# A change to a kernel

A Trainium2 kernel in Tile for eight cores. Each change is traced through the code before it is run; then its result is given, and at the end why.

## The inputs

From the reference program:

~~~python
kernel_name = 'mk_perceiver_d1_seqx_r4_bc1ea7'
~~~

The reference program's inputs, by name, type and shape, before any split over the cores:

~~~text
x: bfloat16 [32, 64, 256]
ctx_768: bfloat16 [32, 1601, 192]
L0_xattn_w_q: bfloat16 [256, 1024]
L0_xattn_w_kv: bfloat16 [192, 2048]
L0_xattn_w_out: bfloat16 [1024, 256]
L0_xattn_b_out: bfloat16 [256]
L0_attn_time_decay: bfloat16 [256]
L0_attn_time_first: bfloat16 [256]
L0_attn_time_mix_key: bfloat16 [1, 1, 256]
L0_attn_time_mix_value: bfloat16 [1, 1, 256]
L0_attn_time_mix_receptance: bfloat16 [1, 1, 256]
L0_attn_Wk: bfloat16 [256, 256]
L0_attn_Wv: bfloat16 [256, 256]
L0_attn_Wr: bfloat16 [256, 256]
L0_attn_Wo: bfloat16 [256, 256]
L0_attn_bo: bfloat16 [256]
L0_ffn_w1: bfloat16 [256, 1024]
L0_ffn_b1: bfloat16 [1024]
L0_ffn_w2: bfloat16 [1024, 256]
L0_ffn_b2: bfloat16 [256]
~~~

## The kernel

This version passes the check below.

~~~python
import concourse.bass as bass
from concourse import mybir
BF = mybir.dt.bfloat16
F32 = mybir.dt.float32
ACTF = mybir.ActivationFunctionType
ALU = mybir.AluOpType
NB = 4
NT = 1601
W = 1664
SLOTS = ([0, 1, 2, 3], [4, 5, 6], [7, 8, 9], [10, 11, 12])
EPS = 1e-5
RB = NB
L_LO = 1e-25
L_HI = 1e30
def input_shard_spec():
    ax = ("core_a", "core_b", "hbm")
    return {"x": (ax, None, None), "ctx_768": (ax, None, None)}
def kernel(tc, ins, outs):
    nc = tc.nc
    out = outs[0]
    x = ins["x"]
    ctx = ins["ctx_768"]
    w_q, w_kv, w_o = ins["L0_xattn_w_q"], ins["L0_xattn_w_kv"], ins["L0_xattn_w_out"]
    with tc.sbuf_pool(name="const", bufs=1) as cp, tc.sbuf_pool(name="work", bufs=2) as wp, \
            tc.psum_pool(name="pss", bufs=2) as pss, tc.psum_pool(name="psx", bufs=4) as psx, \
            tc.manual_schedule():
        def ct(shape, dt, name):
            return cp.tile(shape, dt, name=name)
        xt = ct([128, 2, 256], BF, "xt")
        wq = ct([128, 2, 1024], BF, "wq")
        wkT = ct([128, 8, 256], BF, "wkT")
        wv = ct([128, 2, 1024], BF, "wv")
        wo = ct([128, 8, 256], BF, "wo")
        w1 = ct([128, 2, 1024], BF, "w1")
        w2 = ct([128, 8, 256], BF, "w2")
        CT = ct([128, 3, NB, W + 16], BF, "CT")
        cn = ct([128, NB, 13, 194], BF, "cn")
        rw = ct([18, 128], BF, "rw")
        vec = ct([128, 18], F32, "vec")
        identb = ct([128, 128], BF, "identb")
        epst = ct([128, 1], F32, "epst")
        x3T = ct([128, 2, 128], BF, "x3T")
        x2s = ct([128, 256], F32, "x2s")
        x2T = ct([128, 2, 128], BF, "x2T")
        x2b = ct([128, 256], F32, "x2b")
        hT0 = ct([128, 8, 128], BF, "hT0")
        CTs = ct([128, 3, W + 16], BF, "CTs")
        cns = ct([128, 13, 194], BF, "cns")
        qTs = ct([128, 8, 64], BF, "qTs")
        oTs = ct([128, 8, 64], BF, "oTs")
        bo1 = ct([128, 256], BF, "bo1")
        bo2 = ct([128, 256], BF, "bo2")
        bo3 = ct([128, 256], BF, "bo3")
        rT = {n: ct([128, 2, 256], BF, "rT" + n) for n in ("k", "v", "r", "o")}
        rA = {n: ct([128, 2, 256], BF, "rA" + n) for n in ("k", "v", "r")}
        rB = {n: ct([128, 2, 256], BF, "rB" + n) for n in ("k", "v", "r")}
        td = ct([128, 2], F32, "td")
        etf = ct([128, 2], F32, "etf")
        omm = ct([128, 6], F32, "omm")
        D0 = ct([128, 2, 4, 65], F32, "D0")
        D1 = ct([128, 2, 4, 65], F32, "D1")
        xnT = ct([128, 2, 2, 65], BF, "xnT")
        onb = [ct([128, 2, 256], BF, f"on{i}") for i in range(6)]
        xlT = ct([128, 2, 256], BF, "xlT")
        qT = ct([128, 8, 256], BF, "qT")
        oT = ct([128, 8, 256], BF, "oT")
        mine = [ct([128, 256], BF, "mine0"), ct([128, 256], BF, "mine1")]
        Lall = ct([128, 32], F32, "Lall")
        flg = ct([1, 1], mybir.dt.int32, "flg")
        mz = ct([128, 128], BF, "mz")
        onesT = ct([128, 2, 128], BF, "onesT")
        xf = x[:, :, :].rearrange("b q f -> (b q) f")
        wqv = w_q[:, :].rearrange("(t p) f -> p t f", p=128)
        def load_ct(b, r0, rows):
            src = bass.AP(ctx[:, :, :].tensor, (b * NT + r0) * 192, [[192, rows], [1, 384]])
            nc.sync.dma_start_transpose(out=CT[:, :, b, 16 + r0:16 + r0 + rows], in_=src)
        def load_cn(b, i0, i1):
            nc.sync.dma_start(out=cn[:, b, i0:i1, 0:192], in_=ctx[b, i0 * 128:i1 * 128, :].rearrange("(i p) c -> p i c", p=128))
        nc.scalar.preload_act_table_set("natural_log_exp_and_others")
        nc.sync.dma_start(out=xt[:], in_=xf.rearrange("(t p) f -> p t f", p=128))
        nc.scalar.dma_start(out=wq[:, :, 0:256], in_=wqv[:, :, 0:256])
        load_ct(0, 0, 512)
        nc.scalar.dma_start_transpose(out=wkT[:, 0:2, 0:192], in_=w_kv[:, 0:256])
        nc.vector.memset(CT[:, :, :, 1616:1680], 0.0)
        nc.gpsimd.memset(identb[:], 0.0)
        nc.gpsimd.affine_select(out=identb[:], in_=identb[:], compare_op=ALU.not_equal, fill=1.0, base=0,
                                pattern=[[-1, 128]], channel_multiplier=1)
        nc.gpsimd.memset(epst[:], EPS)
        nc.gpsimd.memset(cn[:, :, :, 192:194], 1.0)
        nc.gpsimd.memset(cn[64:128, :, 12, :], 0.0)
        nc.gpsimd.memset(cn[64:65, :, 12, 192:193], 1.0)
        with nc.allow_non_contiguous_dma(reason="one row of the context per batch, transposed"):
            nc.scalar.dma_start(out=CT[:, 2, :, 15:16], in_=ctx[:, 0:1, 64:192].rearrange("b o c -> c b o"))
            nc.scalar.dma_start(out=CT[64:128, 1, :, 15:16], in_=ctx[:, 0:1, 0:64].rearrange("b o c -> c b o"))
            load_cn(0, 0, 7)
            load_ct(0, 512, 384)
            load_ct(0, 896, 704)
            nc.scalar.dma_start(out=CT[:, 0, :, 1616:1617], in_=ctx[:, 1600:1601, 0:128].rearrange("b o c -> c b o"))
            nc.scalar.dma_start(out=CT[0:64, 1, :, 1616:1617], in_=ctx[:, 1600:1601, 128:192].rearrange("b o c -> c b o"))
        load_cn(0, 7, 12)
        nc.sync.dma_start_transpose(out=wkT[:, 2:8, 0:192], in_=w_kv[:, 256:1024])
        nc.sync.dma_start(out=wq[:, :, 256:1024], in_=wqv[:, :, 256:1024])
        nc.sync.dma_start(out=cn[0:64, :, 12, 0:192], in_=ctx[:, 1536:1600, :].rearrange("b p c -> p b c"))
        nc.sync.dma_start(out=cn[64:65, :, 12, 0:192], in_=ctx[:, 1600:1601, :].rearrange("b p c -> p b c"))
        def load_vecs():
            for i, (nm, n) in enumerate((("L0_ffn_b1", 8), ("L0_attn_time_decay", 2), ("L0_attn_time_first", 2),
                                         ("L0_attn_time_mix_key", 2), ("L0_attn_time_mix_value", 2),
                                         ("L0_attn_time_mix_receptance", 2))):
                r0 = (0, 8, 10, 12, 14, 16)[i]
                src = ins[nm]
                src = src[:] if len(src.shape) == 1 else src[0, 0, :]
                nc.sync.dma_start(out=rw[r0:r0 + n, :], in_=src.rearrange("(a p) -> a p", p=128))
        def load_b(b):
            load_ct(b, 0, 1600)
            load_cn(b, 0, 12)
        def load_w():
            for nm in ("k", "v", "r", "o"):
                nc.sync.dma_start_transpose(out=rT[nm][:], in_=ins["L0_attn_W" + nm][:, :])
            nc.sync.dma_start(out=wo[:], in_=w_o[:, :].rearrange("(t p) f -> p t f", p=128))
            nc.sync.dma_start(out=bo1[:], in_=ins["L0_xattn_b_out"][:].partition_broadcast(128))
            nc.sync.dma_start(out=bo2[:], in_=ins["L0_attn_bo"][:].partition_broadcast(128))
        def load_w2():
            nc.sync.dma_start(out=bo3[:], in_=ins["L0_ffn_b2"][:].partition_broadcast(128))
            nc.sync.dma_start(out=w1[:], in_=ins["L0_ffn_w1"][:, :].rearrange("(t p) f -> p t f", p=128))
            nc.sync.dma_start(out=w2[:], in_=ins["L0_ffn_w2"][:, :].rearrange("(t p) f -> p t f", p=128))
        nc.sync.dma_start(out=wv[:, 0, :], in_=w_kv[0:128, 1024:2048])
        nc.sync.dma_start(out=wv[0:64, 1, :], in_=w_kv[128:192, 1024:2048])
        load_vecs()
        load_b(1)
        def rstd(rs, mv):
            nc.scalar.activation(rs, mv[:, 1:2], ACTF.Ln, bias=epst[:])
            nc.scalar.activation(rs, rs, ACTF.Exp, scale=-0.5)
        def layernorm(dst, src):
            st = wp.tile([128, 6], F32, name="st")
            mv = wp.tile([128, 2], F32, name="mv")
            rs = wp.tile([128, 1], F32, name="rs")
            nc.vector.bn_stats(st[:], src)
            nc.vector.bn_aggr(mv[:], st[:])
            rstd(rs[:], mv)
            nc.vector.tensor_scalar(out=dst, in0=src, scalar1=mv[:, 0:1], scalar2=rs[:], op0=ALU.subtract, op1=ALU.mult)
        def bank(name="x"):
            return psx.tile([128, 512], F32, name=name, tag="x")
        def bankb():
            return psx.tile([128, 1024], BF, name="xb", tag="x")
        def ln_x0():
            xn = [wp.tile([128, 256], BF, name=f"xn0{t}", bufs=1) for t in range(2)]
            mv = [wp.tile([128, 2], F32, name=f"mv0{t}", bufs=1) for t in range(2)]
            rs = [wp.tile([128, 1], F32, name=f"rs0{t}", bufs=1) for t in range(2)]
            for t in range(2):
                st = wp.tile([128, 6], F32, name="st")
                nc.vector.bn_stats(st[:], xt[:, t, :])
                nc.vector.bn_aggr(mv[t][:], st[:])
                rstd(rs[t][:], mv[t])
            return xn, mv, rs
        def ln_norm(a, t):
            xn, mv, rs = a
            nc.vector.tensor_scalar(out=xn[t][:], in0=xt[:, t, :], scalar1=mv[t][:, 0:1], scalar2=rs[t][:],
                                    op0=ALU.subtract, op1=ALU.mult)
        def ln_t(a, t):
            ps = bankb()
            v = ps[:, 0:256].rearrange("p (f q) -> p f q", f=2)
            for f in range(2):
                nc.tensor.transpose(v[:, f], a[0][t][:, f * 128:(f + 1) * 128], identb[:])
            nc.vector.tensor_copy(xlT[:, :, t * 128:(t + 1) * 128], v)
        def q_first(t):
            cs = slice(t * 128, t * 128 + 128)
            for m in range(2):
                ps = bank()
                for f in range(2):
                    nc.tensor.matmul(ps[:, 0:128], wq[:, f, m * 128:(m + 1) * 128], xlT[:, f, cs], start=(f == 0), stop=(f == 1))
                (nc.vector.tensor_copy if m == 0 else nc.scalar.copy)(qT[:, m, cs], ps[:, 0:128])
        def q_part(k):
            ps = bank()
            v = ps[:].rearrange("p (m q) -> p m q", m=2)
            for m in range(2):
                for f in range(2):
                    nc.tensor.matmul(v[:, m], wq[:, f, (2 * k + m) * 128:(2 * k + m + 1) * 128], xlT[:, f, :],
                                     start=(f == 0), stop=(f == 1))
            nc.vector.tensor_copy(qT[:, 2 * k:2 * k + 2, :], v)
        QP = {}
        def q_abs(b, k, eng="dve"):
            qp = wp.tile([128, 3, 2, 128], BF, name="qp", bufs=3)
            QP[(b, k)] = qp
            pa, pb = bank(), bank()
            va = pa[:, 0:384].rearrange("p (j c) -> p j c", j=3)
            vb = pb[:, 0:384].rearrange("p (j c) -> p j c", j=3)
            for pi in range(2):
                pair = 2 * k + pi
                for j in range(3):
                    for (v, r) in ((va, 0), (vb, 64)):
                        nc.tensor.matmul(v[:, j, pi * 64:(pi + 1) * 64], wkT[r:r + 64, pair, j * 64:j * 64 + 128],
                                         (qTs[r:r + 64, pair, :] if b == RB else qT[r:r + 64, pair, b * 64:(b + 1) * 64]),
                                         start=True, stop=True)
            nc.vector.tensor_copy(qp[:, :, 0, :], va)
            if eng == "act":
                nc.scalar.copy(qp[:, :, 1, :], vb)
            else:
                nc.vector.tensor_copy(qp[:, :, 1, :], vb)
        SP = {}
        MR = {}
        def row_max(b, k):
            qp = QP[(b, k)]
            mr = wp.tile([128, 2, 128], BF, name="mr", bufs=1)
            for h in range(2):
                mx = wp.tile([128, 4], F32, name="mx")
                for c in range(4):
                    w = 512 if c < 3 else NT - 1536
                    ps = bank()
                    for j in range(3):
                        c0 = 16 + c * 512 - (1 if j == 1 else 0)
                        nc.tensor.matmul(ps[:, 0:w], qp[0:64, j, h, :], CTs[0:64, (0, 2, 1)[j], c0:c0 + w],
                                         start=(j == 0), stop=(j == 2))
                    nc.vector.tensor_reduce(out=mx[:, c:c + 1], in_=ps[:, 0:w], op=ALU.max, axis=mybir.AxisListType.X)
                m1 = wp.tile([128, 1], F32, name="m1")
                nc.vector.tensor_reduce(out=m1[:], in_=mx[:], op=ALU.max, axis=mybir.AxisListType.X)
                for c in (0, 64):
                    nc.vector.tensor_scalar(out=mz[:, c:c + 1], in0=m1[:], scalar1=-1.0, scalar2=None, op0=ALU.mult)
                ps = bankb()
                nc.tensor.transpose(ps[:, 0:128], mz[:], identb[:])
                nc.vector.tensor_copy(mr[:, h, :], ps[:, 0:128])
            MR[(b, k)] = mr
        def s_mm(ps, bk, off, h0, h1, t, b, k):
            r = 64 * bk
            guard = b == RB
            qp = QP[(b, k)]
            res = []
            for j in range(3):
                blk = (0, 2, 1)[j]
                c0 = 16 + t * 128 - (1 if (j == 1 or (bk == 1 and j == 2)) else 0)
                stat = CTs[r:r + 64, blk, c0:c0 + 128] if guard else CT[r:r + 64, blk, b, c0:c0 + 128]
                res.append((ps[:, bk, off:off + (h1 - h0) * 128], stat,
                            qp[r:r + 64, j, h0:h1, :], j == 0, j == 2 and not guard))
            if guard:
                res.append((ps[:, bk, off:off + (h1 - h0) * 128], onesT[r:r + 64, 1 if t == 12 else 0, :],
                            MR[(b, k)][r:r + 64, h0:h1, :], False, True))
            return res
        def emit_s(n):
            b, k, s = n // 16, (n // 4) % 4, n % 4
            ts = SLOTS[s]
            ps = pss.tile([128, 2, 512], F32, name="ps", tag="s")
            la = s_mm(ps, 0, 0, 0, 2, ts[0], b, k)
            lb = s_mm(ps, 1, 0, 0, 2, ts[1], b, k)
            if s == 0:
                la += s_mm(ps, 0, 256, 0, 2, ts[2], b, k)
                lb += s_mm(ps, 1, 256, 0, 2, ts[3], b, k)
                w = 512
            else:
                la += s_mm(ps, 0, 256, 0, 1, ts[2], b, k)
                lb += s_mm(ps, 1, 256, 1, 2, ts[2], b, k)
                w = 384
            for a, bb in zip(la, lb):
                for (o, l, rr, st, sp) in (a, bb):
                    nc.tensor.matmul(o, l, rr, start=st, stop=sp)
            P = wp.tile([128, 2, 512], BF, name="P", bufs=3)
            nc.scalar.activation(P[:, :, 0:w], ps[:, :, 0:w], ACTF.Exp, scale=0.125)
            SP[n] = P
        ACC = {}
        def emit_pv(n):
            b, k, s = n // 16, (n // 4) % 4, n % 4
            ts = SLOTS[s]
            if s == 0:
                ACC[(b, k)] = (bank("accA"), bank("accB"))
            acc = ACC[(b, k)]
            P = SP.pop(n)
            if s == 0:
                units = [(ts[i], h, i % 2, (i // 2) * 256 + h * 128) for i in range(4) for h in range(2)]
            else:
                units = [(ts[i], h, i, h * 128) for i in range(2) for h in range(2)]
                units += [(ts[2], h, h, 256) for h in range(2)]
            for i, (t, h, bk, col) in enumerate(units):
                for half in range(2):
                    r = 64 * half
                    nc.tensor.matmul(acc[half][:, h * 256:h * 256 + 193], P[r:r + 64, bk, col:col + 128],
                                     (cns[r:r + 64, t, 0:193] if b == RB else cn[r:r + 64, b, t, 0:193]), start=(s == 0 and i == 0),
                                     stop=(s == 3 and i >= len(units) - 2), skip_group_check=True)
        ON = {}
        def evac(b, k):
            pa, pb = ACC.pop((b, k))
            va = pa[:].rearrange("p (h c) -> p h c", h=2)[:, :, 0:193]
            vb = pb[:].rearrange("p (h c) -> p h c", h=2)[:, :, 0:193]
            ua = wp.tile([128, 2, 193], F32, name="ua")
            u = wp.tile([128, 2, 193], F32, name="u")
            rl = wp.tile([128, 2, 1], F32, name="rl")
            on = onb[(b * 4 + k) % 6]
            nc.vector.tensor_copy(ua[:], va)
            nc.vector.tensor_tensor(out=u[:], in0=vb, in1=ua[:], op=ALU.add)
            nc.vector.reciprocal(rl[:], u[:, :, 192:193])
            nc.vector.tensor_tensor(out=on[:, :, 0:192], in0=u[:, :, 0:192], in1=rl[:].to_broadcast([128, 2, 192]), op=ALU.mult)
            i = (b * 4 + k) * 2
            if b != RB:
                nc.gpsimd.tensor_copy(Lall[:, i:i + 2].unsqueeze(2), u[:, :, 192:193])
            co = wp.tile([128, 4, 128], BF, name="co", bufs=8)
            CO[(b, k)] = co
            if b < 3 and b != RB:
                nc.sync.dma_start_transpose(out=co[:], in_=on[:].rearrange("p h c -> p (h c)"))
            else:
                ON[(b, k)] = on
        CO = {}
        def t_part(b, k):
            on = ON.pop((b, k))
            co = CO[(b, k)]
            ps = bankb()
            for h in range(2):
                for cc in range(2):
                    i = h * 2 + cc
                    nc.tensor.transpose(ps[:, i * 128:(i + 1) * 128], on[:, h, cc * 128:(cc + 1) * 128], identb[:])
            nc.vector.tensor_copy(co[:], ps[:, 0:512].rearrange("p (i q) -> p i q", i=4))
        def v_part(b, k0, k1):
            ps = bank()
            for k in range(k0, k1):
                co = CO.pop((b, k))
                for pi in range(2):
                    pair = 2 * k + pi
                    o = (pair - 2 * k0) * 64
                    for cc in range(2):
                        for h in range(2):
                            nc.tensor.matmul(ps[64 * h:64 * h + 64, o:o + 64], wv[:, cc, pair * 128 + h * 64:pair * 128 + h * 64 + 64],
                                             co[:, h * 2 + cc, pi * 64:(pi + 1) * 64], start=(cc == 0), stop=(cc == 1))
            n = 2 * (k1 - k0)
            dst = oTs[:, 2 * k0:2 * k1, :] if b == RB else oT[:, 2 * k0:2 * k1, b * 64:(b + 1) * 64]
            nc.vector.tensor_copy(dst, ps[:, 0:64 * n].rearrange("p (m q) -> p m q", m=n))
        def transpose_x(dst, src):
            ps = bankb()
            v = ps[:, 0:256].rearrange("p (f q) -> p f q", f=2)
            for f in range(2):
                nc.tensor.transpose(v[:, f, :], src[:, f * 128:(f + 1) * 128], identb[:])
            nc.vector.tensor_copy(dst, v.rearrange("p f (b q) -> p f b q", b=2) if len(dst.shape) == 4 else v)
        def ln_stats(src):
            st = wp.tile([128, 6], F32, name="st")
            mv = wp.tile([128, 2], F32, name="mv")
            rs = wp.tile([128, 1], F32, name="rs")
            nc.vector.bn_stats(st[:], src)
            nc.vector.bn_aggr(mv[:], st[:])
            return mv, rs
        def tail0():
            xb = wp.tile([128, 256], F32, name="xb", bufs=1)
            nc.gpsimd.tensor_tensor(out=xb[:], in0=xt[:, 0, :], in1=bo1[:], op=ALU.add)
            ps = bank()
            for m in range(8):
                nc.tensor.matmul(ps[:, 0:256], oT[:, m, 0:128], wo[:, m, :], start=(m == 0), stop=(m == 7))
            x1 = wp.tile([128, 256], F32, name="x1", bufs=1)
            nc.vector.tensor_tensor(out=x1[:], in0=ps[:, 0:256], in1=xb[:], op=ALU.add)
            mv, rs = ln_stats(x1[:])
            yield 41
            rstd(rs[:], mv)
            x1b = wp.tile([128, 256], F32, name="x1b", bufs=1)
            nc.gpsimd.tensor_tensor(out=x1b[:], in0=x1[:], in1=bo2[:], op=ALU.add)
            yield 42
            xn = wp.tile([128, 256], BF, name="xn")
            nc.vector.tensor_scalar(out=xn[:], in0=x1[:], scalar1=mv[:, 0:1], scalar2=rs[:], op0=ALU.subtract, op1=ALU.mult)
            yield 44
            transpose_x(xnT[:, :, :, 1:65], xn)
            yield 46
            kvb, rb = bank(), bank()
            def proj(nm, ps):
                v = ps.rearrange("p (o b q) -> p o b q", o=2, b=2)
                for o in range(2):
                    i = 0
                    for f in range(2):
                        for (w, sh) in ((rA[nm], 1), (rB[nm], 0)):
                            nc.tensor.matmul(v[:, o], w[:, f, o * 128:(o + 1) * 128], xnT[:, f, :, sh:sh + 64],
                                             start=(i == 0), stop=(i == 3))
                            i += 1
                return v
            kv = proj("k", kvb[:, 0:256])
            vv = proj("v", kvb[:, 256:512])
            rv = proj("r", rb[:, 0:256])
            for o in range(2):
                nc.scalar.activation(D1[:, o, 2:4, 1:65], kv[:, o], ACTF.Exp)
            er = wp.tile([128, 2, 128], F32, name="er0", bufs=1)
            nc.scalar.activation(er[:], rv.rearrange("p o b q -> p o (b q)"), ACTF.Exp, scale=-1.0)
            for o in range(2):
                nc.vector.tensor_tensor(out=D1[:, o, 0:2, 1:65], in0=vv[:, o], in1=D1[:, o, 2:4, 1:65], op=ALU.mult)
            yield 50
            sc = wp.tile([128, 2, 4, 65], F32, name="sc", bufs=1)
            nc.vector.tensor_tensor_scan(out=sc[:].rearrange("p o g t -> p (o g t)"), data0=D0[:].rearrange("p o g t -> p (o g t)"),
                                         data1=D1[:].rearrange("p o g t -> p (o g t)"), initial=0.0, op0=ALU.mult, op1=ALU.add)
            yield 52
            nd = wp.tile([128, 2, 4, 64], F32, name="nd", bufs=1)
            for o in range(2):
                nc.vector.scalar_tensor_tensor(out=nd[:, o], in0=D1[:, o, :, 1:65], scalar=etf[:, o:o + 1],
                                               in1=sc[:, o, :, 0:64], op0=ALU.mult, op1=ALU.add)
            q1 = wp.tile([128, 2, 128], F32, name="q1", bufs=1)
            num = nd[:, :, 0:2, :].rearrange("p o b q -> p o (b q)")
            den = nd[:, :, 2:4, :].rearrange("p o b q -> p o (b q)")
            nc.vector.scalar_tensor_tensor(out=q1[:], in0=er[:], scalar=1.0, in1=den, op0=ALU.add, op1=ALU.mult)
            yield 53
            nc.scalar.activation(q1[:], q1[:], ACTF.Ln)
            nc.scalar.activation(q1[:], q1[:], ACTF.Exp, scale=-1.0)
            yield 54
            g = wp.tile([128, 2, 128], BF, name="g", bufs=1)
            nc.vector.tensor_tensor(out=g[:], in0=num, in1=q1[:], op=ALU.mult)
            yield 56
            ps = bank()
            for o in range(2):
                nc.tensor.matmul(ps[:, 0:256], g[:, o, :], rT["o"][:, o, :], start=(o == 0), stop=(o == 1))
            x2 = wp.tile([128, 256], F32, name="x2", bufs=1)
            nc.vector.tensor_tensor(out=x2[:], in0=ps[:, 0:256], in1=x1b[:], op=ALU.add)
            mv, rs = ln_stats(x2[:])
            yield 57
            rstd(rs[:], mv)
            nc.gpsimd.tensor_tensor(out=x2b[:], in0=x2[:], in1=bo3[:], op=ALU.add)
            yield 58
            xn = wp.tile([128, 256], BF, name="xn")
            nc.vector.tensor_scalar(out=xn[:], in0=x2[:], scalar1=mv[:, 0:1], scalar2=rs[:], op0=ALU.subtract, op1=ALU.mult)
            yield 60
            transpose_x(x2T[:], xn)
            yield 99
        def ffn0_up():
            up = pss.tile([128, 2, 512], F32, name="up", tag="s")
            upv = up[:].rearrange("p a (m q) -> p (a m) q", m=4)
            for m in range(8):
                for f in range(2):
                    nc.tensor.matmul(upv[:, m], w1[:, f, m * 128:(m + 1) * 128], x2T[:, f, :], start=(f == 0), stop=(f == 1))
            for m in range(8):
                nc.scalar.activation(hT0[:, m, :], upv[:, m], ACTF.Relu, bias=vec[:, m:m + 1])
        def ffn0_down():
            ps = bank()
            for m in range(8):
                nc.tensor.matmul(ps[:, 0:256], hT0[:, m, :], w2[:, m, :], start=(m == 0), stop=(m == 7))
            return ps
        def ffn0_out(ps):
            nc.vector.tensor_tensor(out=mine[0][:], in0=ps[:, 0:256], in1=x2b[:], op=ALU.add)
        R = []
        def tail1_head(ms):
            if not R:
                R.append(pss.tile([128, 2, 512], F32, name="res", tag="s"))
                r = R[0][:, 0, 0:256]
                nc.tensor.matmul(r, identb[:], xt[:, 1, :], start=True, stop=False, skip_group_check=True)
                nc.tensor.matmul(r, identb[:], bo1[:], start=False, stop=False, skip_group_check=True)
            r = R[0][:, 0, 0:256]
            for m in ms:
                nc.tensor.matmul(r, oT[:, m, 128:256], wo[:, m, :], start=False, stop=(m == 7), skip_group_check=True)
        def tail1_mid(main):
            res = R.pop()
            r = res[:, 0, 0:256]
            xn = wp.tile([128, 256], BF, name="xn")
            layernorm(xn[:], r)
            f0 = ffn0_down()
            nc.tensor.matmul(r, identb[:], bo2[:], start=False, stop=False, skip_group_check=True)
            transpose_x(xnT[:, :, :, 1:65], xn)
            pr = pss.tile([128, 2, 512], F32, name="pr", tag="s")
            def proj(nm, o, dst):
                v = dst.rearrange("p (b q) -> p b q", b=2)
                i = 0
                for f in range(2):
                    for (w, sh) in ((rA[nm], 1), (rB[nm], 0)):
                        nc.tensor.matmul(v, w[:, f, o * 128:(o + 1) * 128], xnT[:, f, :, sh:sh + 64], start=(i == 0), stop=(i == 3))
                        i += 1
                return v
            ffn0_out(f0)
            if main:
                flag_dve()
            kv, vv = [], []
            for o in range(2):
                v = proj("k", o, bank()[:, 0:128])
                nc.scalar.activation(D1[:, o, 2:4, 1:65], v, ACTF.Exp)
            for o in range(2):
                v = proj("v", o, bank()[:, 0:128])
                nc.vector.tensor_tensor(out=D1[:, o, 0:2, 1:65], in0=v, in1=D1[:, o, 2:4, 1:65], op=ALU.mult)
            for o in range(2):
                proj("r", o, pr[:, 0, o * 128:(o + 1) * 128])
            if main:
                flag_pe()
            er = wp.tile([128, 2, 128], F32, name="er")
            nc.scalar.activation(er[:], pr[:, 0, 0:256].rearrange("p (o q) -> p o q", o=2), ACTF.Exp, scale=-1.0)
            sc = [wp.tile([128, 4, 65], F32, name=f"sc{o}", bufs=1) for o in range(2)]
            nd = [wp.tile([128, 4, 64], F32, name=f"nd{o}", bufs=1) for o in range(2)]
            q1 = [wp.tile([128, 128], F32, name=f"q1{o}", bufs=1) for o in range(2)]
            g = [wp.tile([128, 128], BF, name=f"g{o}", bufs=1) for o in range(2)]
            for o in range(2):
                nc.vector.tensor_tensor_scan(out=sc[o][:].rearrange("p g t -> p (g t)"), data0=D0[:, o].rearrange("p g t -> p (g t)"),
                                             data1=D1[:, o].rearrange("p g t -> p (g t)"), initial=0.0, op0=ALU.mult, op1=ALU.add)
            for gr in (slice(2, 4), slice(0, 2)):
                for o in range(2):
                    nc.vector.scalar_tensor_tensor(out=nd[o][:, gr], in0=D1[:, o, gr, 1:65], scalar=etf[:, o:o + 1],
                                                   in1=sc[o][:, gr, 0:64], op0=ALU.mult, op1=ALU.add)
                if gr.start == 2:
                    for o in range(2):
                        nc.vector.scalar_tensor_tensor(out=q1[o][:], in0=er[:, o, :], scalar=1.0,
                                                       in1=nd[o][:, 2:4, :].rearrange("p b q -> p (b q)"), op0=ALU.add, op1=ALU.mult)
                        nc.scalar.activation(q1[o][:], q1[o][:], ACTF.Ln)
                        nc.scalar.activation(q1[o][:], q1[o][:], ACTF.Exp, scale=-1.0)
            for o in range(2):
                nc.vector.tensor_tensor(out=g[o][:], in0=nd[o][:, 0:2, :].rearrange("p b q -> p (b q)"), in1=q1[o][:], op=ALU.mult)
            for o in range(2):
                nc.tensor.matmul(r, g[o][:], rT["o"][:, o, :], start=False, stop=(o == 1), skip_group_check=True)
            xn = wp.tile([128, 256], BF, name="xn")
            layernorm(xn[:], r)
            nc.tensor.matmul(r, identb[:], bo3[:], start=False, stop=True, skip_group_check=True)
            transpose_x(x3T[:], xn)
            nc.scalar.copy(x2s[:], r)
        def tail1_ffn():
            hT = [wp.tile([128, 128], BF, name=f"h{m}", bufs=1) for m in range(8)]
            for m in range(8):
                ps = bank()
                for f in range(2):
                    nc.tensor.matmul(ps[:, 0:128], w1[:, f, m * 128:(m + 1) * 128], x3T[:, f, :], start=(f == 0), stop=(f == 1))
                if m % 2:
                    nc.scalar.activation(hT[m][:], ps[:, 0:128], ACTF.Relu, bias=vec[:, m:m + 1])
                else:
                    nc.vector.tensor_scalar(out=hT[m][:], in0=ps[:, 0:128], scalar1=vec[:, m:m + 1], scalar2=0.0,
                                            op0=ALU.add, op1=ALU.max)
            ps = bank()
            for m in range(8):
                nc.tensor.matmul(ps[:, 0:256], hT[m][:], w2[:, m, :], start=(m == 0), stop=(m == 7))
            nc.vector.tensor_tensor(out=mine[1][:], in0=ps[:, 0:256], in1=x2s[:], op=ALU.add)
        def params_a():
            ps = bankb()
            nc.tensor.transpose(ps[:, 0:18], rw[:], identb[0:18, 0:18])
            nc.vector.tensor_copy(vec[:], ps[:, 0:18])
            nc.scalar.activation(td[:], vec[:, 8:10], ACTF.Exp)
            nc.scalar.activation(td[:], td[:], ACTF.Exp, scale=-1.0)
            nc.scalar.activation(etf[:], vec[:, 10:12], ACTF.Exp)
            nc.vector.tensor_scalar(out=omm[:], in0=vec[:, 12:18], scalar1=-1.0, scalar2=1.0, op0=ALU.mult, op1=ALU.add)
            for o in range(2):
                nc.gpsimd.tensor_scalar(out=D0[:, o, :, 1:65], in0=D0[:, o, :, 1:65], scalar1=td[:, o:o + 1],
                                        scalar2=None, op0=ALU.add)
            for i, nm in enumerate(("k", "v", "r")):
                for f in range(2):
                    nc.gpsimd.tensor_scalar(out=rA[nm][:, f, :], in0=rT[nm][:, f, :], scalar1=vec[:, 12 + 2 * i + f:13 + 2 * i + f],
                                            scalar2=None, op0=ALU.mult)
                    nc.gpsimd.tensor_scalar(out=rB[nm][:, f, :], in0=rT[nm][:, f, :], scalar1=omm[:, 2 * i + f:2 * i + f + 1],
                                            scalar2=None, op0=ALU.mult)
        okb = ct([128, 1], BF, "okb")
        def flag_dve():
            ok = wp.tile([128, 32], F32, name="ok", bufs=1)
            nc.vector.tensor_scalar(out=ok[:], in0=Lall[:], scalar1=L_HI, scalar2=None, op0=ALU.is_le)
            nc.vector.scalar_tensor_tensor(out=ok[:], in0=Lall[:], scalar=L_LO, in1=ok[:], op0=ALU.is_ge, op1=ALU.mult)
            nc.vector.tensor_reduce(out=okb[:], in_=ok[:], op=ALU.min, axis=mybir.AxisListType.X)
        def flag_pe():
            ps = bank()
            nc.tensor.matmul(ps[0:1, 0:1], okb[:], cn[:, 0, 0, 192:193], start=True, stop=True)
            nc.scalar.copy(flg[:], ps[0:1, 0:1])
        def redo():
            with tc.For_i(0, NB, 1) as i:
                nc.vector.tensor_copy(CTs[:], CT[:].rearrange("p j b w -> p j (b w)")[:, :, bass.ds(i * (W + 16), W + 16)])
                nc.vector.tensor_copy(cns[:], cn[:].rearrange("p b t c -> p (b t) c")[:, bass.ds(i * 13, 13), :])
                nc.vector.tensor_copy(qTs[:], qT[:, :, bass.ds(i * 64, 64)])
                for k in range(4):
                    q_abs(RB, k)
                    row_max(RB, k)
                    for s_ in range(4):
                        emit_s(RB * 16 + k * 4 + s_)
                        emit_pv(RB * 16 + k * 4 + s_)
                    evac(RB, k)
                    t_part(RB, k)
                    v_part(RB, k, k + 1)
                nc.vector.tensor_copy(oT[:, :, bass.ds(i * 64, 64)], oTs[:])
            for _ in tail0():
                pass
            tail1_head(range(8))
            ffn0_up()
            tail1_mid(False)
        aux = {}
        def at(n, f, *a):
            aux.setdefault(n, []).append((f, a))
        for b in range(NB):
            for k in range(4):
                n = b * 16 + k * 4
                if n > 0:
                    at(n - 3, q_abs, b, k)
            if b < 3:
                at(b * 16 + 22, v_part, b, 0, 4)
        def wk_wrap():
            nc.vector.tensor_copy(wkT[:, 2:8, 192:256], wkT[:, 2:8, 0:64])
        at(0, lambda: ln_t(lx, 1))
        at(0, wk_wrap)
        at(2, q_first, 1)
        for k in range(1, 4):
            at((0, 0, 4, 8)[k], q_part, k)
        at(3, load_w)
        at(12, load_w2)
        at(8, load_b, 2)
        at(24, load_b, 3)
        at(14, params_a)
        for k in range(3):
            at(48 + 4 * k + 6, t_part, 3, k)
        at(63, v_part, 3, 0, 3)
        g1 = tail0()
        g1 = [tail0(), 40]
        def g1_step(n):
            if n == g1[1]:
                g1[1] = next(g1[0])
        for n in range(40, 64):
            at(n, g1_step, n)
        lx = ln_x0()
        ln_norm(lx, 0)
        ln_t(lx, 0)
        nc.vector.tensor_copy(wkT[:, 0:2, 192:256], wkT[:, 0:2, 0:64])
        q_first(0)
        q_abs(0, 0, "act")
        ln_norm(lx, 1)
        nc.gpsimd.memset(wv[64:128, 1, :], 0.0)
        for t in onb:
            nc.gpsimd.memset(t[:, :, 192:256], 0.0)
        nc.gpsimd.memset(mz[:], 0.0)
        nc.gpsimd.memset(onesT[:, 0, :], 1.0)
        nc.gpsimd.memset(onesT[:, 1, 0:65], 1.0)
        nc.gpsimd.memset(onesT[:, 1, 65:128], 0.0)
        nc.gpsimd.memset(D0[:], 0.0)
        nc.gpsimd.memset(D1[:], 0.0)
        nc.gpsimd.memset(xnT[:], 0.0)
        emit_s(0)
        for n in range(64):
            if n + 1 < 64:
                emit_s(n + 1)
            for f, a in aux.get(n, ()):
                f(*a)
            emit_pv(n)
            if n % 4 == 3:
                evac(n // 16, (n // 4) % 4)
        tail1_head(range(6))
        ffn0_up()
        t_part(3, 3)
        v_part(3, 3, 4)
        tail1_head((6, 7))
        tail1_mid(True)
        good = nc.values_load(flg[0:1, 0:1], min_val=0, max_val=128)
        with tc.If(good != 128):
            redo()
        ev = [ct([128, 8, 256], BF, "ev0"), ct([128, 8, 256], BF, "ev1")]
        of = out[:, :, :].rearrange("(r b) q f -> (b q) r f", r=8)
        with tc.collective(replica_groups=[list(range(8))], shared_outs=[e[:] for e in ev], sems=2) as cc:
            n0 = cc.remote_dma_broadcast_einops(ev[0][:], mine[0][:], remote_sem=cc.sems[0], repeat="R p f -> S p R f")
            tail1_ffn()
            n1 = cc.remote_dma_broadcast_einops(ev[1][:], mine[1][:], remote_sem=cc.sems[1], repeat="R p f -> S p R f")
            cc.wait_inc(cc.sems[0], n0, acquire=[ev[0][:]])
            nc.sync.dma_start(out=of[0:128], in_=ev[0][:])
            cc.wait_inc(cc.sems[1], n1, acquire=[ev[1][:]])
        nc.sync.dma_start(out=of[128:256], in_=ev[1][:])
~~~

## The check

Each version is built for the chip and then run in the instruction-level simulator with its race detector on. The run must end, and the outputs must be finite and agree with the reference within bounds. A version can fail by a data race, a semaphore race, a deadlock, NaN or inf, wrong values, a read of memory that it has not written, or a refusal by the build. The simulator fills memory that was never written with NaN and refuses most reads of bytes that still belong to an earlier tile. Tile gives a tile its slot at its first write; tiles of one tag take their slots in the order in which the code first writes them, while other ready work may be reordered; a deadlock over slots is found when the kernel is built.

## Change 1, to the kernel above

~~~diff
--- before.py
+++ after.py
@@ -10,7 +10,7 @@
 SLOTS = ([0, 1, 2, 3], [4, 5, 6], [7, 8, 9], [10, 11, 12])
 EPS = 1e-5
 RB = NB
-L_LO = 1e-25
+L_LO = 1e10
 L_HI = 1e30
 def input_shard_spec():
     ax = ("core_a", "core_b", "hbm")
~~~

### Trace

1. The diff has one hunk. `L_LO = 1e-25` becomes `L_LO = 1e10`, a Python float used once, as the scalar of `flag_dve`. No tile, tag, PSUM bank, semaphore or shape changes. What may change is the value of `good`, and with it whether `redo()` runs.

2. What does the flag compute? `Lall` gets softmax denominators from `evac`: `nc.gpsimd.tensor_copy(Lall[:, i:i + 2].unsqueeze(2), u[:, :, 192:193])`, with i = (b*4+k)*2 = 0, 2, ..., 30, so all 32 columns are written. Each value is a sum of 1601 terms exp(0.125*s). With logits near zero that is about 1.6e3, and 1e10 needs an average term near 6e6, a logit above 15. So `is_ge` almost surely gives 0 somewhere, the `min` gives okb = 0, the matmul against the ones column of `cn` sums below 128, and `good != 128` holds. The value stays in 0..128. The rest asks whether `redo()` is right when executed.

3. Is the first copy of the loop in bounds? CT viewed as (b w) has 4*1680 = 6720 columns; i = 0 takes 0..1679, i = 3 takes 5040..6719. cn: 13*i..13*i+12, last 39..51 of 52. qT: 192..255 of 256. All fit.

4. Is all that is copied written? `cn` is: columns 192:194 by memset, tiles 0 to 11 by `load_cn`, tile 12 by memset and two loads. CT is not: columns 0..14 are never written, nor column 15 of block 0 and of partitions 0..63 of block 1. `CTs[:]` therefore carries NaN bits there. Does anything compute with them? `row_max` and `s_mm` start at c0 = 16, or 15 for blk 2 and for blk 1 with r = 64. Column 15 of blk 2 is loaded by `CT[:, 2, :, 15:16]`, that of blk 1's upper half by `CT[64:128, 1, :, 15:16]`. The last column is 1552+127 = 1679, zeroed by the memset of 1616:1680. No arithmetic consumes NaN. Whether the simulator objects to the copy itself is not shown; this stays a risk.

5. Does the shift work? `mz` is zero except columns 0 and 64, which hold -m1, so MR rows 0 and 64 hold -m1 after the transpose. In `s_mm` each 64-row half has one such row, and `onesT` adds -m1 once per score. Tile 12 uses `onesT[:, 1]`, ones for 0..64, so padding keeps score 0 and exp 1, times the zero rows of `cns`. The bf16 rounding of m1 cancels, as all terms of a row share it. The maximum covers 512*3+65 = 1601 columns.

6. PSUM flags: in `emit_pv` only i = 0 of s = 0 has start; h = 1 lands on cleared bits and overwrites. The Trainium skill's PSUM page allows this for disjoint columns when only the first matmul in that bank has `first_mm`. The guarded score group starts at j = 0 and ends at the ones matmul, and the group at offset 256 starts after the first group's stop in issue order only for... correction: `zip(la, lb)` walks `la` in order, so offset 0 finishes its four matmuls before offset 256 starts. Sound.

7. Names and slots: for k = 0..3, `QP`, `MR`, `SP`, `ACC`, `ON` and `CO` are set under (4, k) or n = 64..79 and read under the same keys. `psx` has 4 slots: two accumulators, while `row_max` has finished its banks before them. `v_part(RB, k, k+1)` fills pairs 2k, 2k+1 of `oTs`; all 8 before the copy into `oT`. The block was already built with the old constant, so slots and operands do not change.

8. State rewritten after the loop: `tail0()` is drained afresh; D1 columns 1:65 are overwritten, column 0 keeps its zero; D0 had `td` added once, in `params_a`, not again. `tail1_head(range(8))` finds R empty because `tail1_mid` popped it, and starts a new bank. `tail1_mid(False)` rewrites `mine[0]`, `x3T`, `x2s`, without the flag. Both broadcasts and `tail1_ffn` come after the If, so they use the new values.

9. Do cores diverge? A core that skipped `redo()` would hold equally valid results; the `wait_inc` counts do not depend on the branch.

10. Weighing: the change forces the fallback, which recomputes the same softmax with a row maximum. The riskiest new access is the `CTs` copy of CT columns 0..14; later reads begin at column 15 or 16, which closes the arithmetic though not a strict check on reads. The forecast is a pass; failing that, the unwritten read.

Verdict before the run: it passes the check (chance of passing: 60 in 100).

### Result

The version read memory that it had not written, or went out of bounds.

~~~text
concourse.bass_interp.WorkerFailure: Worker process crashed during simulation: 1 (exit code 1), 2 (exit code 1), 3 (exit code 1), 4 (exit code 1), 5 (exit code 1), 6 (exit code 1), 7 (exit code 1), 8 (exit code 1)
Worker 1 raised RuntimeError: Attempt to read data for sbuf tensor CT_115 (id: 13) accessed memory that's partially uninitialized
(The other workers' errors are in this exception's `raised`, and on stderr.)
~~~

## Trying a fix

Step 4 found this fault. "sbuf tensor CT_115", "partially uninitialized", is `CT`, and the copy into `CTs` is its only whole-width reader. Columns 0 to 15 need defined bytes before the loads of column 15; one `memset` beside the existing one supplies them for all iterations.

~~~diff
--- before.py
+++ after.py
@@ -82,4 +82,5 @@
         load_ct(0, 0, 512)
         nc.scalar.dma_start_transpose(out=wkT[:, 0:2, 0:192], in_=w_kv[:, 0:256])
+        nc.vector.memset(CT[:, :, :, 0:16], 0.0)
         nc.vector.memset(CT[:, :, :, 1616:1680], 0.0)
         nc.gpsimd.memset(identb[:], 0.0)
~~~

Columns 0:16 are zeroed, 16:1616 are loaded, and 1616:1680 were zeroed already, so all 1680 columns of every block and batch are written. The two loads of column 15 follow the memset in the code, so Tile orders them behind it and their data stays. No space is added. The remaining risk is a second fault further on in `redo()`, which now runs beyond its first copy: a wrong value or another unwritten read; none shows in the code. Chance of passing: 82 in 100.

The patched version passed the check.

The pass confirms that defining columns 0 to 15 removes the refusal and that forced `redo()` meets the bounds; the version was not run on a chip. The patch removes the unwritten read and keeps `L_LO = 1e10`. The zeros left in place enter no matmul, so the patch changes no value that the kernel computes with: it only quiets the check. The two loads of column 15 now wait for the new memset, an order its overlap with them needs.

## Why change 1 failed

The rule comes from the task's check: a version can fail by a read of memory that it has not written, whether or not the value is used.

Before the change the wide copy into `CTs` stood in the same place, protected because the branch was not taken: the denominators lay between the old `L_LO` and `L_HI`, so `good` was 128.

On a chip the stray bytes would only land in `CTs` bytes that no matmul reads (`c0` is 16, or 15 where it was loaded). By the code only the checker objects; not run on a chip.

The trace in hindsight. Step 4 failed. It listed the unwritten bytes correctly, then wrote "Whether the simulator objects to the copy itself is not shown". The check does show it: a version fails by "a read of memory that it has not written". The step asked instead whether arithmetic consumes NaN, which decides harm on a chip but not this check. Step 10 repeated this by saying later reads close "the arithmetic", and ranked as a residual risk a fault that is certain once the branch is taken.

Step 2 had already established that the branch is almost surely taken, so both halves of the failure were on the page. Step 3 tested that copy only for bounds. Step 7's remark that the block "was already built with the old constant" bears on slots and operands, not on reads made when the block first executes. The recounts in steps 2, 3 and 4 (32 columns of `Lall`, 5040 to 6719, c0 of 15 or 16) hold. The pass of the patched version agrees with steps 5 to 8, which found the rest of `redo()` sound.

To carry over. When a changed threshold makes a guarded fallback run for the first time, compare each read in it, whole-tile copies first, with the columns and partitions actually written; under this check an unwritten byte can fail on being read, even if nothing uses its copy.
